# A change to a kernel

A Trainium2 kernel in raw Bass. Each change is traced through the code before it is run; then its result is given, and at the end why.

## The inputs

From the reference program:

~~~python
kernel_name = 'mk_recurrent_d1_jaxref_r2_e43003'
_drawn_inputs = setup_inputs
def setup_inputs(seed: int=0):
    np.random.seed(seed)
    _w = jnp.asarray
    def _L0_attn_setup():
        import jax, jax.numpy as jnp
        import numpy as np
        B, C, L = (64, 256, 2048)
        key = jax.random.key(seed)
        x = jax.random.normal(key, (B, C, L), dtype=jnp.float32)
        return {'x': x}
    _L0_attn_in = _L0_attn_setup()
    def _L0_ffn_setup():
        import jax, jax.numpy as jnp
        import numpy as np
        def sparsemax(z):
            E = z.shape[-1]
            z_sorted = -jnp.sort(-z, axis=-1)
            z_cum = jnp.cumsum(z_sorted, axis=-1)
            k = jnp.arange(1, E + 1, dtype=z.dtype)
            support = 1.0 + k * z_sorted > z_cum
            k_z = jnp.sum(support, axis=-1, keepdims=True)
            tau_sum = jnp.take_along_axis(z_cum, k_z.astype(jnp.int32) - 1, axis=-1)
            tau = (tau_sum - 1.0) / k_z.astype(z.dtype)
            return jnp.maximum(z - tau, 0.0)
        key = jax.random.key(seed)
        ks = jax.random.split(key, 6)
        B, S, D_IN, D_OUT, E, R = (8, 1024, 2048, 2048, 8, 16)
        x = jax.random.normal(ks[0], (B, S, D_IN), dtype=jnp.float32)
        W_base = jax.random.normal(ks[1], (D_OUT, D_IN), dtype=jnp.float32) * D_IN ** (-0.5)
        b_base = jax.random.normal(ks[2], (D_OUT,), dtype=jnp.float32) * 0.01
        W_router = jax.random.normal(ks[3], (E, D_IN), dtype=jnp.float32) * D_IN ** (-0.5)
        b_router = jnp.zeros((E,), dtype=jnp.float32)
        lora_A = jax.random.normal(ks[4], (E, D_IN, R), dtype=jnp.float32) * D_IN ** (-0.5)
        lora_B = jnp.zeros((E, R, D_OUT), dtype=jnp.float32)
        return {'x': x, 'W_base': W_base, 'b_base': b_base, 'W_router': W_router, 'b_router': b_router, 'lora_A': lora_A, 'lora_B': lora_B}
    _L0_ffn_in = _L0_ffn_setup()
    _d = {'L0_attn_x': _L0_attn_in['x'], 'L0_ffn_W_base': _L0_ffn_in['W_base'], 'L0_ffn_b_base': _L0_ffn_in['b_base'], 'L0_ffn_W_router': _L0_ffn_in['W_router'], 'L0_ffn_b_router': _L0_ffn_in['b_router'], 'L0_ffn_lora_A': _L0_ffn_in['lora_A'], 'L0_ffn_lora_B': _L0_ffn_in['lora_B']}
    _x0 = _d['L0_attn_x']
    _d['L0_attn_x'] = jax.random.normal(jax.random.fold_in(jax.random.key(seed), 1), (2, 2048, 2048), dtype=_x0.dtype)
    del _x0
    return _d
def setup_inputs(seed=0):
    import zlib
    import numpy as np
    out = dict(_drawn_inputs(seed))
    spreads = {'L0_ffn_b_router': (0.0, 0.658), 'L0_ffn_lora_B': (0.0, 0.1)}
    factors = {'L0_ffn_b_base': 8.0}
    for name, (base, spread) in spreads.items():
        noise = np.random.default_rng([zlib.crc32(name.encode()), seed]).standard_normal(out[name].shape)
        drawn = base * np.exp(spread * noise) if base else spread * noise
        out[name] = jnp.asarray(drawn.astype(out[name].dtype))
    for name, factor in factors.items():
        out[name] = (out[name] * factor).astype(out[name].dtype)
    return out
~~~

## The kernel

This version passes the check below. Parts that the changes do not touch are left out, as marked.

~~~python
def build(nc, x, W, b_base, Wr, b_router, lora_A, lora_B, out, g_dram):
    from contextlib import ExitStack
    import concourse.bass as bass
    from concourse import mybir
    F32, F16, BF16, U32 = mybir.dt.float32, mybir.dt.float16, mybir.dt.bfloat16, mybir.dt.uint32
    ALU = mybir.AluOpType
    ACT = mybir.ActivationFunctionType
    AX = mybir.AxisListType
    ds = bass.ds
    P = 128
    _, C, L = x.shape
    O = W.shape[0]
    E, _, R = lora_A.shape
    ER = E * R
    KB = L // P
    CH = 512
    NQ = L // CH
    BPQ = CH // P
    HALF = KB // 2
    PAIRS = C // P
    AUG = ER + E
    XS = 2.0 ** 8
    EPS = 1e-5
    AHEAD = 1
    EXP = 1 << 23
    B_PAIRS = 8
    B_STATS = PAIRS // B_PAIRS
    D_STEPS = B_PAIRS
    D_PAIRS = (PAIRS - B_PAIRS) // D_STEPS
    B_TILES = 2 * B_PAIRS
    WT = O // P
    IT_A, IT_R, IT_AT, IT_W = 0, 1, 2, 3
    ITEMS = IT_W + WT
    G_X0 = 0
    G_A = G_X0 + 4
    G_X1 = G_A + 4
    G_AT = G_X1 + 4
    G_W = G_AT + 4
    G_X2 = G_W + 4 * WT
    TB = G_X2 - 4 * 2
    HB = TB - 4
    PX = 8
    xr = x.rearrange("b c l -> (b c) l")
    outr = out.rearrange("b c l -> (b c) l")
    with ExitStack() as ctx:
        def sb(name, shape, dt):
            return ctx.enter_context(nc.sbuf_tensor(name, shape, dt))
        def sem(name):
            return ctx.enter_context(nc.semaphore(name))
        w_hi = sb("w_hi", [P, KB, O], F16)
        w_lo = sb("w_lo", [P, KB, O], F16)
        a_hi = sb("a_hi", [P, KB, AUG], F16)
        a_lo = sb("a_lo", [P, KB, AUG], F16)
        b_lora = sb("b_lora", [ER, O], F32)
        unscale = sb("unscale", [P, O], BF16)
        bias = sb("bias", [P, O], F32)
# ... lines 57 to 60 left out
        xc = sb("xc", [P, 2, CH], F32)
        zs = sb("zs", [P, 2, CH], F32)
        ident = sb("ident", [P, P], F32)
        mean = sb("mean", [P, 2, PAIRS + 1], F32)
        rs = sb("rs", [P, 2, PAIRS + 1], F32)
        rstd = sb("rstd", [P, 2, PAIRS + 1], F32)
        nmr = sb("nmr", [P, 2, PAIRS + 1], F32)
# ... lines 68 to 70 left out
        vare = sb("vare", [P, 2], F32)
        std = sb("std", [P, 2], F32)
        r2 = sb("r2", [P, 2], F32)
        l1 = sb("l1", [P, ITEMS], F32)
        eb = sb("eb", [P, ITEMS], U32)
        sc = sb("sc", [P, ITEMS], U32)
        us = sb("us", [P, ITEMS], U32)
# ... lines 78 to 92 left out
        sp_n = sb("sp_n", [P, 4], F32)
        work = sb("work", [P, 4 * L + 1024], F32)
        stage = [work[:, (2 + k) % 4 * L:((2 + k) % 4 + 1) * L] for k in range(4)]
        a_grouped = bias[:, :]
        diag = [work[:, 4 * L + k * CH:4 * L + (k + 1) * CH] for k in range(2)]
        acc = [work[:, n * L:(n + 1) * L] for n in range(2)]
        xp = [work[:, (2 + n) * L:(3 + n) * L] for n in range(2)]
# ... lines 100 to 106 left out
        zb = [ctx.enter_context(nc.psum_tensor(f"zb{k}", [P, CH], F32)) for k in range(4)]
        tp = [ctx.enter_context(nc.psum_tensor(f"tp{k}", [P, CH], F32)) for k in range(2)]
        hb = ctx.enter_context(nc.psum_tensor("hb", [P, CH], F32))
        hwb = ctx.enter_context(nc.psum_tensor("hwb", [P, CH], F32))
        s_const = sem("s_const")
        s_ident = sem("s_ident")
        s_x0 = sem("s_x0")
        s_item = [sem(f"s_item{k}") for k in range(4)]
        s_ag = sem("s_ag")
        s_l1 = sem("s_l1")
        s_scaled = sem("s_scaled")
        s_at = sem("s_at")
# ... lines 119 to 123 left out
        s_rowu = sem("s_rowu")
        s_var = sem("s_var")
        s_std = sem("s_std")
        s_rstd = sem("s_rstd")
        s_xc = [sem(f"s_xc{k}") for k in range(2)]
        s_xn = sem("s_xn")
        s_tp = sem("s_tp")
# ... lines 131 to 135 left out
        s_hwT = sem("s_hwT")
# ... lines 137 to 139 left out
        s_gst = [sem(f"s_gst{k}") for k in range(2)]
        s_xp = sem("s_xp")
        s_xnp = sem("s_xnp")
        s_acc = sem("s_acc")
# ... lines 144 to 150 left out
        TILES_D = 2 * D_PAIRS
# ... lines 152 to 161 left out
        UNITS = len(units)
# ... lines 163 to 167 left out
        def tile_of(i, t):
            return B_TILES + TILES_D * i + t, B_PAIRS + D_PAIRS * i + t // 2, t % 2
        def next_of(j, n):
            return (j, 1) if n == 0 else (j + 1, 0)
        def rows(n, j):
            return ds(j * P + n * C, P)
        def cols(q):
            return slice(q * CH, (q + 1) * CH)
        def unit_place(i, u):
# ... lines 177 to 181 left out
        block = ctx.enter_context(nc.Block())
        @block.sync
        def _(sp):
            raw0 = [bias[:, :], b_lora[:, :]]
            for n in range(2):
                sp.dma_start(raw0[n], xr[rows(n, 0), :]).then_inc(s_x0, 16)
            sp.dma_start(stage[IT_A].rearrange("p (e v) -> p e v", e=E),
                         lora_A.rearrange("e (p k) r -> p e (k r)", p=P)).then_inc(s_item[IT_A], 16)
            sp.dma_start(stage[IT_R][0:E, :], Wr).then_inc(s_item[IT_R], 16)
            def load_chunk(T, j, n, q, group=None):
                if group is not None:
                    sp.wait_ge(s_tp, group + 1)
                sp.dma_start(xc[:, q % 2, :], xr[rows(n, j), cols(q)]).then_inc(s_xc[q % 2], 16)
            def load_w(m):
                k = (IT_W + m) % 4
                sp.dma_start(stage[k], W[m * P:(m + 1) * P, :]).then_inc(s_item[k], 16)
            load_chunk(0, 0, 0, 0)
            load_chunk(0, 0, 0, 1)
            load_w(0)
            load_chunk(0, 0, 0, 2, G_X0)
            load_chunk(0, 0, 0, 3, G_X0 + 1)
            load_chunk(1, 0, 1, 0, G_X0 + 2)
            load_chunk(1, 0, 1, 1, G_X0 + 3)
            sp.wait_ge(s_ag, 1)
            load_w(1)
            sp.wait_ge(s_rt, 1)
            load_w(2)
            sp.wait_ge(s_var, 1)
            sp.dma_start(b_lora[:, :], lora_B.rearrange("e r o -> (e r) o")).then_inc(s_const, 16)
            sp.dma_start(bias_r[:, :], b_router.rearrange("(a e) -> a e", a=1).to_broadcast([P, E]))\
                .then_inc(s_const, 16)
            sp.wait_ge(s_tp, G_A + 4)
            sp.dma_start(bias[:, :], b_base.rearrange("(a o) -> a o", a=1).to_broadcast([P, O])).then_inc(s_const, 16)
            load_chunk(1, 0, 1, 2, G_X1)
            load_chunk(1, 0, 1, 3, G_X1 + 1)
            load_chunk(2, 1, 0, 0, G_X1 + 2)
            load_chunk(2, 1, 0, 1, G_X1 + 3)
            for m in range(3, WT):
                sp.wait_ge(s_tp, G_AT + 4 * (m - 2))
                load_w(m)
            def load_pair(p, order):
                if not isinstance(order, int) or order > 0:
                    sp.wait_ge(s_acc, AHEAD + order)
                for n in range(2):
                    sp.dma_start(xp[n], xr[rows(n, p), :]).then_inc(s_xp, 16)
            sp.wait_ge(s_tp, G_X2)
            load_pair(1, 0)
            load_chunk(2, 1, 0, 2, G_X2)
            load_chunk(2, 1, 0, 3, G_X2 + 1)
            load_pair(0, 1)
            with sp.Fori(1, B_PAIRS) as i:
                for n in range(2):
                    T = 2 * i + n
# ... lines 235 to 238 left out
            for k in range(2):
                sp.wait_ge(s_gst[k], AHEAD + 16 * B_TILES * 2)
            def load_unit(i, k, ahead=0):
                n, j, q, _ = unit_place(i, units[k])
                b = k % 2
                down = ahead * P
                sp.dma_start(xa[b], xr[down:, :][rows(n, j), cols(q)]).then_inc(s_fl[b], 16)
                sp.dma_start(xo[b], xr[down:, :][rows(1 - n, j), cols(q)]).then_inc(s_fl[b], 16)
                if units[k][0] == "early":
# ... lines 248 to 281 left out
        def _(pool):
            nc.gpsimd.memset(ident[:, :], 0.0).then_inc(s_ident, 1)
            nc.gpsimd.memset(ones[:, :], 1.0).then_inc(s_ident, 1)
            nc.gpsimd.memset(one8[:, :], 1.0).then_inc(s_ident, 1)
            for e in range(E):
                nc.gpsimd.memset(kio[:, e:e + 1], float(e + 1)).then_inc(s_ident, 1)
            for s in (s_hw, s_hwT, s_hwtp, s_z, s_acc, *s_gst, *s_out):
                nc.gpsimd.nop().then_inc(s, AHEAD)
            for tab in (mean, rs):
                nc.gpsimd.memset(tab[:, :, :], 0.0).then_inc(s_ident, 1)
            pool.wait_ge(s_ident, 5 + E)
            nc.gpsimd.affine_select(out=ident[:, :], in_=ident[:, :], compare_op=ALU.not_equal, fill=1.0,
                                    base=0, pattern=[[-1, P]], channel_multiplier=1).then_inc(s_ident, 1)
        IDENT = 6 + E
        def item_dst(w, a, m, q):
            if m >= IT_W:
                return w[:, 4 * q:4 * q + 4, (m - IT_W) * P:(m - IT_W + 1) * P]
            return a[:, 4 * q:4 * q + 4, 0:ER]
        def item_group(m):
            return G_AT if m == IT_AT else G_W + 4 * (m - IT_W)
        def x_group(T):
            return (G_X0, G_X1, G_X2)[T]
        @block.scalar
        def _(act):
            def row_sums(m):
                np_ = E if m == IT_R else P
                if m == IT_AT:
                    act.wait_ge(s_at, 1)
                else:
                    act.wait_ge(s_item[m % 4], 16 * (m // 4 + (m % 4 != IT_AT)))
                if m == IT_AT:
                    spare = a_lo[:, :, 0:ER]
                else:
                    at = (m - IT_W if m >= IT_W else WT - 1) * P
                    spare = w_lo[0:np_, :, at:at + P]
                nc.scalar.activation(spare, stage[m % 4][0:np_, :].rearrange("p (k c) -> p k c", k=KB), ACT.Abs,
                                     accum_out=l1[0:np_, m:m + 1]).then_inc(s_l1, 1)
            def root():
                nc.scalar.activation(std[:, :], vare[:, :], ACT.Sqrt).then_inc(s_std, 1)
            def evacuate(dst, bank, group):
                act.wait_ge(s_tp, group + 1)
                nc.scalar.activation(dst, tp[bank][:, :].rearrange("p (k r) -> p k r", k=4), ACT.Copy)\
                    .then_inc(s_hi, 1)
            def item_hi(m):
                for q in range(4):
                    evacuate(item_dst(w_hi, a_hi, m, q), q % 2, item_group(m) + q)
            def hi_part(n, q, group):
                evacuate(xt_hi[:, n, 4 * q:4 * q + 4, :], q % 2, group)
            def hwT_out(T, n):
                act.wait_ge(s_hwtp, AHEAD + T + 1)
                nc.scalar.activation(hwT[:, n, :], hwb[0:ER, 0:P], ACT.Copy).then_inc(s_hwT, 1)
            def silu(count, b):
                act.wait_ge(s_zb, count + 1)
                nc.scalar.activation(zs[:, b, :], zs[:, b, :], ACT.Silu).then_inc(s_g, 1)
            def store_g(count, b, n, j, q):
                act.wait_ge(s_g, count + 1)
                act.dma_start(g_dram[ds(j * P + n * B_PAIRS * P, P), cols(q)], zs[:, b, :]).then_inc(s_gst[b], 16)
            act.wait_ge(s_var, 1)
            root()
            row_sums(IT_R)
            act.wait_ge(s_rt, 1)
            nc.scalar.activation(a_hi[:, :, ER:AUG], hb[:, 0:P].rearrange("p (k e) -> p k e", e=E), ACT.Copy)\
                .then_inc(s_rhi, 1)
# ... lines 345 to 349 left out
            row_sums(IT_AT)
            item_hi(IT_AT)
            for m in range(IT_W, ITEMS):
                if m + 1 < ITEMS:
                    row_sums(m + 1)
                item_hi(m)
                c, place = divmod(m - IT_W - 4, 4)
                if c == 0 and place < 2:
                    hwT_out(place, place)
                if c >= 1 and place == 0:
                    for n in range(2):
                        silu(2 * (c - 1) + n, n)
                    for n in range(2):
                        store_g(2 * (c - 1) + n, n, n, 0, c - 1)
            def pair_root(order):
                act.wait_ge(s_var, order + 2)
                root()
            def pair_norm(order):
                act.wait_ge(s_rstd, order + 2)
                for n in range(2):
                    nc.scalar.activation(xp[n], xp[n], ACT.Identity, scale=r2[:, n:n + 1],
                                         bias=std[:, n:n + 1]).then_inc(s_xnp, 1)
            for n in range(2):
                silu(4 + n, n)
            for n in range(2):
                store_g(4 + n, n, n, 0, 2)
            pair_root(0)
            pair_norm(0)
            act.wait_ge(s_z, AHEAD + 7)
            for q in range(4):
                hi_part(0, q, G_X2 + q)
            for n in range(2):
                silu(6 + n, n)
            for n in range(2):
                store_g(6 + n, n, n, 0, 3)
            pair_root(1)
            pair_norm(1)
            with act.Fori(1, B_PAIRS) as i:
                for n in range(2):
                    T = 2 * i + n
                    p = B_STATS * i + n
                    def hi(q):
                        hi_part(1 - n, q, TB + 4 * (T + 1) + q)
                    pair_root(p)
                    pair_norm(p)
                    act.wait_ge(s_z, AHEAD + 4 * T)
                    hi(0)
                    hi(1)
# ... lines 398 to 407 left out
                    store_g(4 * T + 3, 1, n, i, 3)
            act.wait_ge(s_d, 1)
            nc.scalar.activation(ex[:, :], ex[:, :], ACT.Exp).then_inc(s_e, 1)
            def norm_unit(i, k):
# ... lines 412 to 435 left out
                    def norms(group):
                        for k in group:
                            norm_unit(i, k)
                    def hi(q):
                        hi_part(1 - n, q, TB + PX + 4 * (T + 1) + q)
# ... lines 441 to 457 left out
        def _(dve):
            v = nc.vector
            def row_stats(src):
                for n in range(2):
                    for q in range(NQ):
                        v.bn_stats(bn[:, n, q, :], src[n][:, cols(q)])
                dve.drain()
                for n in range(2):
                    v.bn_aggr(mv[:, n, :], bn[:, n, :, :])
                dve.drain()
                v.tensor_scalar(vare[:, :], mv[:, :, 1], EPS, None, ALU.add).then_inc(s_var, 1)
            def row_tables(j, count):
                dve.wait_ge(s_std, count)
                v.reciprocal(r2[:, :], std[:, :])
                dve.drain()
                v.scalar_tensor_tensor(out=std[:, :], in0=mv[:, :, 0], scalar=-1.0, in1=r2[:, :],
                                       op0=ALU.mult, op1=ALU.mult)
                v.tensor_copy(mean[:, :, ds(j, 1)].rearrange("p n a -> p (n a)"), mv[:, :, 0])
                v.tensor_scalar(rs[:, :, ds(j, 1)].rearrange("p n a -> p (n a)"), r2[:, :], XS, None, ALU.mult)
                v.tensor_copy(rstd[:, :, ds(j, 1)].rearrange("p n a -> p (n a)"), r2[:, :])
                dve.drain()
                v.tensor_copy(nmr[:, :, ds(j, 1)].rearrange("p n a -> p (n a)"), std[:, :]).then_inc(s_rstd, 1)
            def scale_item(m):
                np_ = E if m == IT_R else P
                one = slice(m, m + 1)
                dve.wait_ge(s_l1, {IT_R: 1, IT_W: 2, IT_AT: 3}.get(m, m))
                v.tensor_scalar(l1[0:np_, one], l1[0:np_, one], 2.0 ** -100, None, ALU.max)
                dve.drain()
                v.tensor_scalar(eb[0:np_, one], l1[0:np_, one].bitcast(U32), 0xFF * EXP, None, ALU.bitwise_and)
                dve.drain()
                v.tensor_scalar(sc[0:np_, one], eb[0:np_, one], -1.0, float((2 * 127 + 14) * EXP), ALU.mult, ALU.add)
                v.tensor_scalar(us[0:np_, one], eb[0:np_, one], float(-(14 + 8) * EXP), None, ALU.add)
                dve.drain()
                v.tensor_scalar(isc[0:np_, one], sc[0:np_, one].bitcast(F32), XS, None, ALU.mult)
                v.tensor_scalar(stage[m % 4][0:np_, :], stage[m % 4][0:np_, :], sc[0:np_, one].bitcast(F32), None,
                                ALU.mult).then_inc(s_scaled, 1)
            def norm_chunk(T, j, n, q):
                dve.wait_ge(s_xc[q % 2], 16 * (2 * T + q // 2 + 1))
                v.tensor_scalar(xc[:, q % 2, :], xc[:, q % 2, :], mean[:, n, ds(j, 1)], rs[:, n, ds(j, 1)],
                                ALU.subtract, ALU.mult).then_inc(s_xn, 1)
            def split(dst, hi, bank, count):
                dve.wait_ge(s_hi, count)
                v.tensor_tensor(dst, tp[bank][:, :].rearrange("p (k r) -> p k r", k=4), hi, ALU.subtract)\
                    .then_inc(s_lo, 1)
            def lo_part(n, q, count):
                split(xt_lo[:, n, 4 * q:4 * q + 4, :], xt_hi[:, n, 4 * q:4 * q + 4, :], q % 2, count)
            def item_lo(m):
                for q in range(4):
                    split(item_dst(w_lo, a_lo, m, q), item_dst(w_hi, a_hi, m, q), q % 2, item_group(m) + q + 1 - 4)
            def build_diag(slot, columns):
                for a, (col, np_) in enumerate(columns):
                    v.tensor_scalar(slot[0:np_, a * P:a * P + np_], ident[0:np_, 0:np_], col, None, ALU.mult)
                dve.drain()
                v.memset(sp_n[:, :], 0.0).then_inc(s_diag, 1)
            def build_rows(c):
                if c:
                    dve.wait_ge(s_row, 2 * c + 1)
                for k, table in enumerate((us[:, :].bitcast(F32), isc[:, :])):
                    build_diag(diag[k], [(table[:, IT_W + 4 * c + a:IT_W + 4 * c + a + 1], P) for a in range(4)])
            def read_rows(c):
                dve.wait_ge(s_row, 2 * c + 2)
                v.tensor_copy(unscale[:, cols(c)], hwb[:, :]).then_inc(s_rowu, 1)
                dve.wait_ge(s_row, 2 * c + 3)
                v.tensor_tensor(b_lora[:, cols(c)], b_lora[:, cols(c)], hb[:, :], ALU.mult).then_inc(s_rowu, 1)
            dve.wait_ge(s_x0, 32)
            row_stats([bias[:, :], b_lora[:, :]])
            dve.wait_ge(s_ident, IDENT)
            row_tables(0, 1)
            dve.drain()
            scale_item(IT_R)
            norm_chunk(0, 0, 0, 0)
            norm_chunk(0, 0, 0, 1)
            dve.wait_ge(s_item[IT_A], 16)
            v.tensor_copy(a_grouped.rearrange("p (k e r) -> p k e r", k=KB, e=E),
                          stage[IT_A].rearrange("p (e k r) -> p k e r", e=E, k=KB)).then_inc(s_ag, 1)
            dve.wait_ge(s_rhi, 1)
            v.tensor_tensor(a_lo[:, :, ER:AUG], hb[:, 0:P].rearrange("p (k e) -> p k e", e=E),
                            a_hi[:, :, ER:AUG], ALU.subtract).then_inc(s_rowu, 1)
            for q in range(4):
                lo_part(0, q, G_X0 + q + 1)
                if q < 2:
                    norm_chunk(0, 0, 0, q + 2)
            norm_chunk(1, 0, 1, 0)
            norm_chunk(1, 0, 1, 1)
            at = stage[IT_AT].rearrange("a (p k) -> a k p", k=KB)
            for q in range(4):
                dve.wait_ge(s_tp, G_A + q + 1)
                v.tensor_copy(at[:, 4 * q:4 * q + 4, :], tp[q % 2][:, :].rearrange("p (k o) -> p k o", k=4))\
                    .then_inc(s_lo, 1)
            dve.drain()
            v.memset(sp_n[:, :], 0.0).then_inc(s_at, 1)
            for q in range(4):
                lo_part(1, q, G_X1 + q + 1 - 4)
                if q < 2:
                    norm_chunk(1, 0, 1, q + 2)
            scale_item(IT_AT)
            scale_item(IT_W)
            dve.drain()
            build_diag(diag[0], [(us[:, IT_AT:IT_AT + 1].bitcast(F32), P), (us[0:E, IT_R:IT_R + 1].bitcast(F32), E)])
            item_lo(IT_AT)
            dve.wait_ge(s_row, 1)
            v.tensor_copy(unscale_aug[:, :], hb[:, 0:AUG]).then_inc(s_rowu, 1)
            dve.drain()
            def mix_h(T):
                dve.wait_ge(s_h, T + 1)
                dve.wait_ge(s_hwtp, AHEAD + T)
                v.tensor_tensor(haug[:, :], hb[:, 0:AUG], unscale_aug[:, :], ALU.mult)
                dve.drain()
                v.tensor_tensor(sp_z[:, :], haug[:, ER:AUG], bias_r[:, :], ALU.add)
                dve.drain()
                v.max(sp_s[:, :], sp_z[:, :])
                dve.drain()
                v.tensor_tensor_scan(sp_c[:, :], one8[:, :], sp_s[:, :], 0.0, ALU.mult, ALU.add)
                v.tensor_tensor(sp_k[:, :], sp_s[:, :], kio[:, :], ALU.mult)
                dve.drain()
                v.scalar_tensor_tensor(out=sp_u[:, :], in0=sp_k[:, :], scalar=1.0, in1=sp_c[:, :],
                                       op0=ALU.add, op1=ALU.is_gt, accum_out=sp_n[:, 0:1])
                dve.drain()
                v.scalar_tensor_tensor(out=sp_v[:, :], in0=sp_s[:, :], scalar=1.0, in1=sp_u[:, :],
                                       op0=ALU.mult, op1=ALU.mult, accum_out=sp_n[:, 1:2])
                v.reciprocal(sp_n[:, 2:3], sp_n[:, 0:1])
                dve.drain()
                v.tensor_scalar(sp_n[:, 3:4], sp_n[:, 1:2], -1.0, sp_n[:, 2:3], ALU.add, ALU.mult)
                dve.drain()
                v.tensor_scalar(sp_w[:, :], sp_z[:, :], sp_n[:, 3:4], 0.0, ALU.subtract, ALU.max)
                dve.drain()
                v.tensor_tensor(hw[:, :].rearrange("p (e r) -> p e r", e=E),
                                haug[:, 0:ER].rearrange("p (e r) -> p e r", e=E),
                                sp_w[:, :].rearrange("p (e a) -> p e a", a=1).to_broadcast([P, E, R]),
                                ALU.mult).then_inc(s_hw, 1)
            def z_out(chunks):
                for count, bank, q, b in chunks:
                    dve.wait_ge(s_z, AHEAD + count + 1)
                    v.tensor_tensor(zs[:, b, :], zb[bank][:, :], unscale[:, cols(q)], ALU.mult).then_inc(s_zused, 1)
                dve.drain()
                for count, bank, q, b in chunks:
                    v.tensor_tensor(zs[:, b, :], zs[:, b, :], bias[:, cols(q)], ALU.add).then_inc(s_zb, 1)
            def first_z_out(c):
                for n in range(2):
                    if c:
                        dve.wait_ge(s_gst[n], AHEAD + 16 * c)
                z_out([(2 * c + n, 2 * (c % 2) + n, c, n) for n in range(2)])
            def g_stored(T, q):
                dve.wait_ge(s_gst[q % 2], AHEAD + 16 * (2 * T + q // 2))
            dve.wait_ge(s_const, 48)
            for m in range(IT_W, ITEMS):
                c, place = divmod(m - IT_W - 4, 4)
                if m + 1 < ITEMS:
                    scale_item(m + 1)
                if place == 2:
                    dve.drain()
                    build_rows(c + 1)
                if c == 0 and place < 2:
                    mix_h(place)
                item_lo(m)
                if c >= 1 and place == 0:
                    first_z_out(c - 1)
                if place == 3:
                    read_rows(c + 1)
            first_z_out(2)
            dve.wait_ge(s_tp, G_X2)
            v.memset(acc[0], 0.0)
            v.memset(acc[1], 0.0)
            dve.drain()
            def pair_stats(p, order):
                dve.wait_ge(s_xp, 32 * order + 32)
                row_stats(xp)
                row_tables(p, order + 2)
            def pair_sums(order, half):
                part = slice(half * 1024, half * 1024 + 1024)
                if half == 0:
                    dve.wait_ge(s_xnp, 2 * order + 2)
                v.tensor_tensor(dtmp, xp[1][:, part], xp[0][:, part], ALU.subtract)
                dve.drain()
                v.tensor_tensor(xp[0][:, part], xp[0][:, part], dtmp, ALU.mult)
                v.tensor_tensor(xp[1][:, part], xp[1][:, part], dtmp, ALU.mult)
                dve.drain()
                v.tensor_tensor(acc[0][:, part], acc[0][:, part], xp[0][:, part], ALU.add)
                last = v.tensor_tensor(acc[1][:, part], acc[1][:, part], xp[1][:, part], ALU.subtract)
                if half == 1:
                    dve.drain()
                    v.memset(sp_v[:, :], 0.0).then_inc(s_acc, 1)
            pair_stats(1, 0)
            dve.drain()
            norm_chunk(2, 1, 0, 0)
            norm_chunk(2, 1, 0, 1)
            pair_sums(0, 0)
            lo_part(0, 0, HB + 4 * 2 + 1)
            norm_chunk(2, 1, 0, 2)
            lo_part(0, 1, HB + 4 * 2 + 2)
            norm_chunk(2, 1, 0, 3)
            pair_sums(0, 1)
            lo_part(0, 2, HB + 4 * 2 + 3)
            lo_part(0, 3, HB + 4 * 2 + 4)
            first_z_out(3)
            pair_stats(0, 1)
            pair_sums(1, 0)
            pair_sums(1, 1)
            with dve.Fori(1, B_PAIRS) as i:
                for n in range(2):
                    T = 2 * i + n
                    nj, nn = next_of(i, n)
                    p = B_STATS * i + n
                    def lo(q):
                        lo_part(nn, q, HB + 4 * (T + 1) + q + 1)
# ... lines 663 to 694 left out
            def p_row(g):
                dve.wait_ge(s_tp, TB + 4 * (B_TILES + 1) + g + 1)
                v.tensor_copy(prow[g // NQ][:, cols(g % NQ)], tp[g % 2][:, :]).then_inc(s_lo, 1)
# ... lines 698 to 734 left out
                    def lo(q):
                        lo_part(nn, q, HB + 4 * (T + 1) + q + 1)
# ... lines 737 to 755 left out
        def _(pe):
            mm = nc.tensor.matmul
            def transpose_group(bank, src, group):
                if not isinstance(group, int) or group >= 2:
                    pe.wait_ge(s_lo, group - 1)
                for a in range(4):
                    last = nc.tensor.transpose(tp[bank][:, a * P:(a + 1) * P], src[:, a * P:(a + 1) * P], ident[:, :])
                last.then_inc(s_tp, 1)
            def transpose_chunk(T, q, group):
                pe.wait_ge(s_xn, 4 * T + q + 1)
                transpose_group(q % 2, xc[:, q % 2, :], group)
            def passes(n, k):
                return ((xt_hi[:, n, k, :], 0), (xt_hi[:, n, k, :], 1), (xt_lo[:, n, k, :], 0))
            def hidden(n):
                for k in range(KB):
                    for a, (lhs, w) in enumerate(passes(n, k)):
                        last = mm(hb[:, 0:AUG], lhs, (a_hi, a_lo)[w][:, k, :], start=(k == 0 and a == 0),
                                  stop=(k == KB - 1 and a == 2))
                last.then_inc(s_h, 1)
            def base(bank, n, c, ks):
                for k in ks:
                    for a, (lhs, w) in enumerate(passes(n, k)):
                        mm(zb[bank][:, :], lhs, (w_hi, w_lo)[w][:, k, cols(c)], start=(k == 0 and a == 0), stop=False)
            def lora(bank, n, c):
                mm(zb[bank][:, :], hwT[:, n, :], b_lora[:, cols(c)], start=False, stop=True).then_inc(s_z, 1)
            def transpose_hw(T):
                pe.wait_ge(s_hw, AHEAD + T + 1)
                pe.wait_ge(s_hwT, AHEAD + T)
                nc.tensor.transpose(hwb[0:ER, 0:P], hw[:, :], ident[:, :]).then_inc(s_hwtp, 1)
            def item_group_pe(m, q):
                if q == 0:
                    pe.wait_ge(s_scaled, 2 if m == IT_AT else m - IT_W + 3)
                transpose_group(q % 2, stage[m % 4][:, 4 * q * P:4 * (q + 1) * P], item_group(m) + q)
            def make_rows(c):
                for k, bank in enumerate((hwb, hb)):
                    pe.wait_ge(s_diag, 2 + 2 * c + k)
                    mm(bank[:, :], ones[:, :], diag[k], start=True, stop=True).then_inc(s_row, 1)
            pe.wait_ge(s_ident, IDENT)
            pe.wait_ge(s_scaled, 1)
            for k in range(KB):
                last = nc.tensor.transpose(hb[:, k * E:(k + 1) * E], stage[IT_R][0:E, k * P:(k + 1) * P],
                                           ident[0:E, 0:E])
            last.then_inc(s_rt, 1)
            for q in range(4):
                transpose_chunk(0, q, G_X0 + q)
            pe.wait_ge(s_ag, 1)
            for q in range(4):
                transpose_group(q % 2, a_grouped[:, 4 * q * P:4 * (q + 1) * P], G_A + q)
            for q in range(4):
                transpose_chunk(1, q, G_X1 + q)
            for q in range(4):
                item_group_pe(IT_AT, q)
            pe.wait_ge(s_diag, 1)
            pe.wait_ge(s_rowu, 1)
            mm(hb[:, 0:ER], ones[:, :], diag[0][:, 0:ER], start=True, stop=True)
            mm(hb[:, ER:AUG], ones[0:E, :], diag[0][0:E, P:P + E], start=True, stop=True).then_inc(s_row, 1)
            for m in range(IT_W, IT_W + 4):
                for q in range(4):
                    item_group_pe(m, q)
            pe.wait_ge(s_rowu, 2)
            make_rows(0)
            pe.wait_ge(s_rowu, 4)
            hidden(0)
            for c in range(NQ - 1):
                banks = [2 * (c % 2) + n for n in range(2)]
                if c == 2:
                    pe.wait_ge(s_zused, 2)
                for place in range(4):
                    for q in range(4):
                        item_group_pe(IT_W + 4 * (c + 1) + place, q)
                        for n in range(2):
                            base(banks[n], n, c, [4 * place + q])
                    if c == 0 and place < 2:
                        transpose_hw(place)
                        if place == 0:
                            hidden(1)
                if c == 0:
                    pe.wait_ge(s_hwT, AHEAD + 2)
                make_rows(c + 1)
                pe.wait_ge(s_rowu, 2 + 2 * (c + 1))
                for n in range(2):
                    lora(banks[n], n, c)
            pe.wait_ge(s_rowu, 2 + 2 * NQ)
            pe.wait_ge(s_zused, 4)
            base(2, 0, 3, range(KB))
            lora(2, 0, 3)
# ... lines 842 to 845 left out
            def tile(T, n, px):
                def next_chunk(q):
                    transpose_chunk(T + 1, q, TB + px + 4 * (T + 1) + q)
                def bank_free(c):
                    pe.wait_ge(s_zused, 4 * T + c - 3)
                pe.wait_ge(s_lo, TB + px + 4 * T + 4)
                pe.wait_ge(s_hw, AHEAD + T)
                hidden(n)
# ... lines 854 to 889 left out
def kernel(L0_attn_x, L0_ffn_W_base, L0_ffn_b_base, L0_ffn_W_router, L0_ffn_b_router, L0_ffn_lora_A, L0_ffn_lora_B):
# ... lines 891 to 900 left out
    args = [nc.dram_tensor(k, a.shape, mybir.dt.from_np(a.dtype), kind="ExternalInput").ap() for k, a in ins.items()]
    shape = ins["in_x"].shape
    out = nc.dram_tensor("out_0", shape, mybir.dt.float32, kind="ExternalOutput").ap()
    g_dram = nc.dram_tensor("g_early", (shape[1], shape[2]), mybir.dt.float32, kind="Internal").ap()
# ... lines 905 to 908 left out
~~~

## The check

Each version is built for the chip and then run in the instruction-level simulator with its race detector on. The run must end, and the outputs must be finite and agree with the reference within bounds. A version can fail by a data race, a semaphore race, a deadlock, NaN or inf, wrong values, a read of memory that it has not written, or a refusal by the build. The simulator fills memory that was never written with NaN and refuses most reads of bytes that still belong to an earlier tile.

## Change 1, to the kernel above

~~~diff
--- before.py
+++ after.py
@@ -71,7 +71,7 @@
         vare = sb("vare", [P, 2], F32)
         std = sb("std", [P, 2], F32)
         r2 = sb("r2", [P, 2], F32)
-        l1 = sb("l1", [P, ITEMS], F32)
+        l1 = sb("l1", [P, 2, ITEMS], F32)
         eb = sb("eb", [P, ITEMS], U32)
         sc = sb("sc", [P, ITEMS], U32)
         us = sb("us", [P, ITEMS], U32)
@@ -93,7 +93,7 @@
         sp_n = sb("sp_n", [P, 4], F32)
         work = sb("work", [P, 4 * L + 1024], F32)
         stage = [work[:, (2 + k) % 4 * L:((2 + k) % 4 + 1) * L] for k in range(4)]
-        a_grouped = bias[:, :]
+        a_grouped, *raw0 = [w_hi[:, 2 * k:2 * k + 2, :].rearrange("p k o -> p (k o)").bitcast(F32) for k in range(3)]
         diag = [work[:, 4 * L + k * CH:4 * L + (k + 1) * CH] for k in range(2)]
         acc = [work[:, n * L:(n + 1) * L] for n in range(2)]
         xp = [work[:, (2 + n) * L:(3 + n) * L] for n in range(2)]
@@ -109,6 +109,7 @@
         hb = ctx.enter_context(nc.psum_tensor("hb", [P, CH], F32))
         hwb = ctx.enter_context(nc.psum_tensor("hwb", [P, CH], F32))
         s_const = sem("s_const")
+        s_bias = sem("s_bias")
         s_ident = sem("s_ident")
         s_x0 = sem("s_x0")
         s_item = [sem(f"s_item{k}") for k in range(4)]
@@ -182,7 +183,6 @@
         block = ctx.enter_context(nc.Block())
         @block.sync
         def _(sp):
-            raw0 = [bias[:, :], b_lora[:, :]]
             for n in range(2):
                 sp.dma_start(raw0[n], xr[rows(n, 0), :]).then_inc(s_x0, 16)
             sp.dma_start(stage[IT_A].rearrange("p (e v) -> p e v", e=E),
@@ -195,37 +195,29 @@
             def load_w(m):
                 k = (IT_W + m) % 4
                 sp.dma_start(stage[k], W[m * P:(m + 1) * P, :]).then_inc(s_item[k], 16)
-            load_chunk(0, 0, 0, 0)
-            load_chunk(0, 0, 0, 1)
             load_w(0)
-            load_chunk(0, 0, 0, 2, G_X0)
-            load_chunk(0, 0, 0, 3, G_X0 + 1)
-            load_chunk(1, 0, 1, 0, G_X0 + 2)
-            load_chunk(1, 0, 1, 1, G_X0 + 3)
             sp.wait_ge(s_ag, 1)
             load_w(1)
             sp.wait_ge(s_rt, 1)
             load_w(2)
-            sp.wait_ge(s_var, 1)
             sp.dma_start(b_lora[:, :], lora_B.rearrange("e r o -> (e r) o")).then_inc(s_const, 16)
             sp.dma_start(bias_r[:, :], b_router.rearrange("(a e) -> a e", a=1).to_broadcast([P, E]))\
                 .then_inc(s_const, 16)
-            sp.wait_ge(s_tp, G_A + 4)
-            sp.dma_start(bias[:, :], b_base.rearrange("(a o) -> a o", a=1).to_broadcast([P, O])).then_inc(s_const, 16)
-            load_chunk(1, 0, 1, 2, G_X1)
-            load_chunk(1, 0, 1, 3, G_X1 + 1)
-            load_chunk(2, 1, 0, 0, G_X1 + 2)
-            load_chunk(2, 1, 0, 1, G_X1 + 3)
             for m in range(3, WT):
                 sp.wait_ge(s_tp, G_AT + 4 * (m - 2))
                 load_w(m)
+                if m == 4:
+                    sp.dma_start(bias[:, :], b_base.rearrange("(a o) -> a o", a=1).to_broadcast([P, O]))\
+                        .then_inc(s_bias, 16)
+                    for q in range(2):
+                        load_chunk(2, 1, 0, q)
             def load_pair(p, order):
-                if not isinstance(order, int) or order > 0:
-                    sp.wait_ge(s_acc, AHEAD + order)
+                sp.wait_ge(s_acc, AHEAD + order)
                 for n in range(2):
                     sp.dma_start(xp[n], xr[rows(n, p), :]).then_inc(s_xp, 16)
-            sp.wait_ge(s_tp, G_X2)
-            load_pair(1, 0)
+            for n in range(2):
+                sp.wait_ge(s_tp, G_X2 - 4 * (2 - n))
+                sp.dma_start(xp[n], xr[rows(n, 1), :]).then_inc(s_xp, 16)
             load_chunk(2, 1, 0, 2, G_X2)
             load_chunk(2, 1, 0, 3, G_X2 + 1)
             load_pair(0, 1)
@@ -303,19 +295,22 @@
             return (G_X0, G_X1, G_X2)[T]
         @block.scalar
         def _(act):
-            def row_sums(m):
+            def row_sums(m, halves=(0, 1)):
                 np_ = E if m == IT_R else P
-                if m == IT_AT:
-                    act.wait_ge(s_at, 1)
-                else:
-                    act.wait_ge(s_item[m % 4], 16 * (m // 4 + (m % 4 != IT_AT)))
-                if m == IT_AT:
-                    spare = a_lo[:, :, 0:ER]
-                else:
-                    at = (m - IT_W if m >= IT_W else WT - 1) * P
-                    spare = w_lo[0:np_, :, at:at + P]
-                nc.scalar.activation(spare, stage[m % 4][0:np_, :].rearrange("p (k c) -> p k c", k=KB), ACT.Abs,
-                                     accum_out=l1[0:np_, m:m + 1]).then_inc(s_l1, 1)
+                if 0 in halves:
+                    if m == IT_AT:
+                        act.wait_ge(s_at, 1)
+                    else:
+                        act.wait_ge(s_item[m % 4], 16 * (m // 4 + (m % 4 != IT_AT)))
+                for h in halves:
+                    part = slice(h * HALF, (h + 1) * HALF)
+                    if m == IT_AT:
+                        spare = a_lo[:, part, 0:ER]
+                    else:
+                        at = (m - IT_W if m >= IT_W else WT - 1) * P
+                        spare = w_lo[0:np_, part, at:at + P]
+                    nc.scalar.activation(spare, stage[m % 4][0:np_, :].rearrange("p (k c) -> p k c", k=KB)[:, part, :],
+                                         ACT.Abs, accum_out=l1[0:np_, h, m:m + 1]).then_inc(s_l1, 1)
             def root():
                 nc.scalar.activation(std[:, :], vare[:, :], ACT.Sqrt).then_inc(s_std, 1)
             def evacuate(dst, bank, group):
@@ -325,6 +320,8 @@
             def item_hi(m):
                 for q in range(4):
                     evacuate(item_dst(w_hi, a_hi, m, q), q % 2, item_group(m) + q)
+                    if q % 2 == 1 and m + 2 < ITEMS:
+                        row_sums(m + 2, (q // 2,))
             def hi_part(n, q, group):
                 evacuate(xt_hi[:, n, 4 * q:4 * q + 4, :], q % 2, group)
             def hwT_out(T, n):
@@ -350,8 +347,6 @@
             row_sums(IT_AT)
             item_hi(IT_AT)
             for m in range(IT_W, ITEMS):
-                if m + 1 < ITEMS:
-                    row_sums(m + 1)
                 item_hi(m)
                 c, place = divmod(m - IT_W - 4, 4)
                 if c == 0 and place < 2:
@@ -361,29 +356,27 @@
                         silu(2 * (c - 1) + n, n)
                     for n in range(2):
                         store_g(2 * (c - 1) + n, n, n, 0, c - 1)
-            def pair_root(order):
-                act.wait_ge(s_var, order + 2)
+            def pair_root(p):
+                act.wait_ge(s_var, p + 1)
                 root()
-            def pair_norm(order):
-                act.wait_ge(s_rstd, order + 2)
+            def pair_norm(order, scale=r2, offset=std):
                 for n in range(2):
-                    nc.scalar.activation(xp[n], xp[n], ACT.Identity, scale=r2[:, n:n + 1],
-                                         bias=std[:, n:n + 1]).then_inc(s_xnp, 1)
+                    nc.scalar.activation(xp[n], xp[n], ACT.Identity, scale=scale[:, n:n + 1],
+                                         bias=offset[:, n:n + 1]).then_inc(s_xnp, 1)
+            pair_root(1)
             for n in range(2):
                 silu(4 + n, n)
-            for n in range(2):
                 store_g(4 + n, n, n, 0, 2)
-            pair_root(0)
+            act.wait_ge(s_rstd, 2)
             pair_norm(0)
             act.wait_ge(s_z, AHEAD + 7)
             for q in range(4):
                 hi_part(0, q, G_X2 + q)
             for n in range(2):
                 silu(6 + n, n)
-            for n in range(2):
                 store_g(6 + n, n, n, 0, 3)
-            pair_root(1)
-            pair_norm(1)
+            act.wait_ge(s_xp, 64)
+            pair_norm(1, rstd[:, :, 0], nmr[:, :, 0])
             with act.Fori(1, B_PAIRS) as i:
                 for n in range(2):
                     T = 2 * i + n
@@ -391,6 +384,7 @@
                     def hi(q):
                         hi_part(1 - n, q, TB + 4 * (T + 1) + q)
                     pair_root(p)
+                    act.wait_ge(s_rstd, p + 1)
                     pair_norm(p)
                     act.wait_ge(s_z, AHEAD + 4 * T)
                     hi(0)
@@ -477,22 +471,31 @@
                 v.tensor_copy(rstd[:, :, ds(j, 1)].rearrange("p n a -> p (n a)"), r2[:, :])
                 dve.drain()
                 v.tensor_copy(nmr[:, :, ds(j, 1)].rearrange("p n a -> p (n a)"), std[:, :]).then_inc(s_rstd, 1)
-            def scale_item(m):
+            def scale_of(m):
                 np_ = E if m == IT_R else P
                 one = slice(m, m + 1)
-                dve.wait_ge(s_l1, {IT_R: 1, IT_W: 2, IT_AT: 3}.get(m, m))
-                v.tensor_scalar(l1[0:np_, one], l1[0:np_, one], 2.0 ** -100, None, ALU.max)
-                dve.drain()
-                v.tensor_scalar(eb[0:np_, one], l1[0:np_, one].bitcast(U32), 0xFF * EXP, None, ALU.bitwise_and)
+                dve.wait_ge(s_l1, 2 * {IT_R: 1, IT_W: 2, IT_AT: 3}.get(m, m))
+                v.tensor_scalar(l1[0:np_, 0, one], l1[0:np_, 0, one], l1[0:np_, 1, one], 2.0 ** -100, ALU.add, ALU.max)
+                dve.drain()
+                v.tensor_scalar(eb[0:np_, one], l1[0:np_, 0, one].bitcast(U32), 0xFF * EXP, None, ALU.bitwise_and)
                 dve.drain()
                 v.tensor_scalar(sc[0:np_, one], eb[0:np_, one], -1.0, float((2 * 127 + 14) * EXP), ALU.mult, ALU.add)
                 v.tensor_scalar(us[0:np_, one], eb[0:np_, one], float(-(14 + 8) * EXP), None, ALU.add)
                 dve.drain()
                 v.tensor_scalar(isc[0:np_, one], sc[0:np_, one].bitcast(F32), XS, None, ALU.mult)
-                v.tensor_scalar(stage[m % 4][0:np_, :], stage[m % 4][0:np_, :], sc[0:np_, one].bitcast(F32), None,
-                                ALU.mult).then_inc(s_scaled, 1)
+            def scale_half(m, h):
+                np_ = E if m == IT_R else P
+                half = stage[m % 4][0:np_, h * L // 2:(h + 1) * L // 2]
+                v.tensor_scalar(half, half, sc[0:np_, m:m + 1].bitcast(F32), None, ALU.mult).then_inc(s_scaled, 1)
+            def scale_item(m):
+                scale_of(m)
+                scale_half(m, 0)
+                scale_half(m, 1)
+            def norm_raw(n, q):
+                v.tensor_scalar(xc[:, q % 2, :], raw0[n][:, cols(q)], mean[:, n, 0:1], rs[:, n, 0:1],
+                                ALU.subtract, ALU.mult).then_inc(s_xn, 1)
             def norm_chunk(T, j, n, q):
-                dve.wait_ge(s_xc[q % 2], 16 * (2 * T + q // 2 + 1))
+                dve.wait_ge(s_xc[q % 2], 16 * (2 * (T - 2) + q // 2 + 1))
                 v.tensor_scalar(xc[:, q % 2, :], xc[:, q % 2, :], mean[:, n, ds(j, 1)], rs[:, n, ds(j, 1)],
                                 ALU.subtract, ALU.mult).then_inc(s_xn, 1)
             def split(dst, hi, bank, count):
@@ -501,9 +504,14 @@
                     .then_inc(s_lo, 1)
             def lo_part(n, q, count):
                 split(xt_lo[:, n, 4 * q:4 * q + 4, :], xt_hi[:, n, 4 * q:4 * q + 4, :], q % 2, count)
-            def item_lo(m):
+            def item_lo(m, between):
                 for q in range(4):
                     split(item_dst(w_lo, a_lo, m, q), item_dst(w_hi, a_hi, m, q), q % 2, item_group(m) + q + 1 - 4)
+                    if q < 3 and m + 1 < ITEMS:
+                        scale_of(m + 1) if q == 0 else scale_half(m + 1, q - 1)
+                    for slot, work_, *args in between:
+                        if slot == q:
+                            work_(*args)
             def build_diag(slot, columns):
                 for a, (col, np_) in enumerate(columns):
                     v.tensor_scalar(slot[0:np_, a * P:a * P + np_], ident[0:np_, 0:np_], col, None, ALU.mult)
@@ -520,13 +528,13 @@
                 dve.wait_ge(s_row, 2 * c + 3)
                 v.tensor_tensor(b_lora[:, cols(c)], b_lora[:, cols(c)], hb[:, :], ALU.mult).then_inc(s_rowu, 1)
             dve.wait_ge(s_x0, 32)
-            row_stats([bias[:, :], b_lora[:, :]])
+            row_stats(raw0)
             dve.wait_ge(s_ident, IDENT)
             row_tables(0, 1)
             dve.drain()
             scale_item(IT_R)
-            norm_chunk(0, 0, 0, 0)
-            norm_chunk(0, 0, 0, 1)
+            norm_raw(0, 0)
+            norm_raw(0, 1)
             dve.wait_ge(s_item[IT_A], 16)
             v.tensor_copy(a_grouped.rearrange("p (k e r) -> p k e r", k=KB, e=E),
                           stage[IT_A].rearrange("p (e k r) -> p k e r", e=E, k=KB)).then_inc(s_ag, 1)
@@ -536,9 +544,9 @@
             for q in range(4):
                 lo_part(0, q, G_X0 + q + 1)
                 if q < 2:
-                    norm_chunk(0, 0, 0, q + 2)
-            norm_chunk(1, 0, 1, 0)
-            norm_chunk(1, 0, 1, 1)
+                    norm_raw(0, q + 2)
+            norm_raw(1, 0)
+            norm_raw(1, 1)
             at = stage[IT_AT].rearrange("a (p k) -> a k p", k=KB)
             for q in range(4):
                 dve.wait_ge(s_tp, G_A + q + 1)
@@ -549,12 +557,11 @@
             for q in range(4):
                 lo_part(1, q, G_X1 + q + 1 - 4)
                 if q < 2:
-                    norm_chunk(1, 0, 1, q + 2)
+                    norm_raw(1, q + 2)
             scale_item(IT_AT)
-            scale_item(IT_W)
             dve.drain()
             build_diag(diag[0], [(us[:, IT_AT:IT_AT + 1].bitcast(F32), P), (us[0:E, IT_R:IT_R + 1].bitcast(F32), E)])
-            item_lo(IT_AT)
+            item_lo(IT_AT, [])
             dve.wait_ge(s_row, 1)
             v.tensor_copy(unscale_aug[:, :], hb[:, 0:AUG]).then_inc(s_rowu, 1)
             dve.drain()
@@ -592,37 +599,31 @@
                 dve.drain()
                 for count, bank, q, b in chunks:
                     v.tensor_tensor(zs[:, b, :], zs[:, b, :], bias[:, cols(q)], ALU.add).then_inc(s_zb, 1)
-            def first_z_out(c):
-                for n in range(2):
-                    if c:
-                        dve.wait_ge(s_gst[n], AHEAD + 16 * c)
-                z_out([(2 * c + n, 2 * (c % 2) + n, c, n) for n in range(2)])
+            def first_z_out(c, n):
+                if c == 0 and n == 0:
+                    dve.wait_ge(s_bias, 16)
+                if c:
+                    dve.wait_ge(s_gst[n], AHEAD + 16 * c)
+                z_out([(2 * c + n, 2 * (c % 2) + n, c, n)])
             def g_stored(T, q):
                 dve.wait_ge(s_gst[q % 2], AHEAD + 16 * (2 * T + q // 2))
-            dve.wait_ge(s_const, 48)
+            dve.wait_ge(s_const, 32)
             for m in range(IT_W, ITEMS):
                 c, place = divmod(m - IT_W - 4, 4)
-                if m + 1 < ITEMS:
-                    scale_item(m + 1)
+                between = []
+                if c == 0 and place < 2:
+                    between.append((1, mix_h, place))
+                if c >= 1 and place < 2:
+                    between.append((1, first_z_out, c - 1, place))
                 if place == 2:
-                    dve.drain()
-                    build_rows(c + 1)
-                if c == 0 and place < 2:
-                    mix_h(place)
-                item_lo(m)
-                if c >= 1 and place == 0:
-                    first_z_out(c - 1)
+                    between.append((3, build_rows, c + 1))
                 if place == 3:
-                    read_rows(c + 1)
-            first_z_out(2)
-            dve.wait_ge(s_tp, G_X2)
-            v.memset(acc[0], 0.0)
-            v.memset(acc[1], 0.0)
-            dve.drain()
+                    between.append((3, read_rows, c + 1))
+                item_lo(m, between)
             def pair_stats(p, order):
                 dve.wait_ge(s_xp, 32 * order + 32)
                 row_stats(xp)
-                row_tables(p, order + 2)
+                row_tables(p, p + 1)
             def pair_sums(order, half):
                 part = slice(half * 1024, half * 1024 + 1024)
                 if half == 0:
@@ -641,6 +642,12 @@
             dve.drain()
             norm_chunk(2, 1, 0, 0)
             norm_chunk(2, 1, 0, 1)
+            first_z_out(2, 0)
+            first_z_out(2, 1)
+            dve.wait_ge(s_tp, G_X2)
+            v.memset(acc[0], 0.0)
+            v.memset(acc[1], 0.0)
+            dve.drain()
             pair_sums(0, 0)
             lo_part(0, 0, HB + 4 * 2 + 1)
             norm_chunk(2, 1, 0, 2)
@@ -649,8 +656,8 @@
             pair_sums(0, 1)
             lo_part(0, 2, HB + 4 * 2 + 3)
             lo_part(0, 3, HB + 4 * 2 + 4)
-            first_z_out(3)
-            pair_stats(0, 1)
+            first_z_out(3, 0)
+            first_z_out(3, 1)
             pair_sums(1, 0)
             pair_sums(1, 1)
             with dve.Fori(1, B_PAIRS) as i:
@@ -784,14 +791,14 @@
                 nc.tensor.transpose(hwb[0:ER, 0:P], hw[:, :], ident[:, :]).then_inc(s_hwtp, 1)
             def item_group_pe(m, q):
                 if q == 0:
-                    pe.wait_ge(s_scaled, 2 if m == IT_AT else m - IT_W + 3)
+                    pe.wait_ge(s_scaled, 4 if m == IT_AT else 2 * (m - IT_W + 3))
                 transpose_group(q % 2, stage[m % 4][:, 4 * q * P:4 * (q + 1) * P], item_group(m) + q)
             def make_rows(c):
                 for k, bank in enumerate((hwb, hb)):
                     pe.wait_ge(s_diag, 2 + 2 * c + k)
                     mm(bank[:, :], ones[:, :], diag[k], start=True, stop=True).then_inc(s_row, 1)
             pe.wait_ge(s_ident, IDENT)
-            pe.wait_ge(s_scaled, 1)
+            pe.wait_ge(s_scaled, 2)
             for k in range(KB):
                 last = nc.tensor.transpose(hb[:, k * E:(k + 1) * E], stage[IT_R][0:E, k * P:(k + 1) * P],
                                            ident[0:E, 0:E])
@@ -825,14 +832,14 @@
                         item_group_pe(IT_W + 4 * (c + 1) + place, q)
                         for n in range(2):
                             base(banks[n], n, c, [4 * place + q])
+                        if place == 3 and q == 1:
+                            if c == 0:
+                                pe.wait_ge(s_hwT, AHEAD + 2)
+                            make_rows(c + 1)
                     if c == 0 and place < 2:
                         transpose_hw(place)
                         if place == 0:
                             hidden(1)
-                if c == 0:
-                    pe.wait_ge(s_hwT, AHEAD + 2)
-                make_rows(c + 1)
-                pe.wait_ge(s_rowu, 2 + 2 * (c + 1))
                 for n in range(2):
                     lora(banks[n], n, c)
             pe.wait_ge(s_rowu, 2 + 2 * NQ)
~~~

### Trace

1. The hunks in order.
- `l1` becomes `[P, 2, ITEMS]`, 76 bytes more per partition. `a_grouped` and the two `raw0` move into `w_hi` as F32 views of k rows 0-1, 2-3 and 4-5. `s_bias` is new.
- Sync: `raw0` is no longer local. The chunk loads for tiles 0 and 1 go, as do the waits on `s_var` and `G_A + 4`. The bias load and two tile-2 chunk loads move to `m == 4`. The first pair load is split by `s_tp`.
- Scalar: `row_sums` works in halves and moves into `item_hi` for item m+2. `pair_root` and `pair_norm` counts change, and pair 0 reuses table column 0.
- Vector: scaling becomes `scale_of` and two `scale_half`. `norm_raw` is new. `item_lo` gets a `between` list. `first_z_out` takes `(c, n)`. The memsets of `acc` move later, and the second statistics of pair 0 go.
- Tensor: `s_scaled` counts double, `make_rows(c + 1)` moves to place 3, q 1, and one `s_rowu` wait goes.

2. The views. `w_hi[:, 2 * k:2 * k + 2, :]` is 2 x 2048 F16 = 8192 bytes, which is 2048 F32. Do later writes to `w_hi` overtake readers? The first is `item_hi(IT_W)`, whose `evacuate` waits `s_tp` at G_W + 1 = 17. PE reaches group 16 only after the A groups (4-7), the X1 groups and `s_scaled` 6. DVE issues that scaling after `norm_raw(1, 3)`, whose `s_xn` PE also waited on. Readers of all three views precede the write.

3. `norm_raw` writes `xc[:, q % 2, :]` with no load wait. For q = 2 it follows `lo_part(0, 0, G_X0 + 1)`, which waits `s_hi` 1. ACT raised that after `s_tp` 1, so PE had finished group 0's read of `xc[0]`. The later trips match: (1, 0) and (1, 1) follow `s_hi` 4, and (1, 2) follows `s_hi` 5. The tile-2 loads at `m == 4` wait `s_tp` G_AT + 8 = 20, past every X1 transpose. The `s_xc` wait for T = 2, q = 0 is 16, the first load on that semaphore. These counts fit.

4. `load_w` and the pair load. With WT = 16, G_X2 = 16 + 64 = 80. `xp[0]` is `stage[0]`, last used by W13 (item 16), transposed by `s_tp` 72 = G_X2 - 8. `xp[1]` is `stage[1]`, last used by W14, transposed by 76. The two waits are exactly these values.

5. Halved sums and scaling. ACT order gives R 2, W0 4, AT 6, W1 8, provided the W0 call in the omitted lines 345-349 keeps its place. `scale_of` waits 2, 4, 6, then 2m, and m = 4 (W1) gives 8. Scaling gives R 2, AT 4, W0 6, and PE waits 2, 4 and 2(m - IT_W + 3) = 6. W0 is scaled inside `item_lo(IT_AT)`, where q = 0 to 2 call `scale_of` and both halves. The l1 instruction takes a [P, 1] pointer and one immediate, a form the Trainium skill's account of VectorE scalar operands permits. `isc` is written without a closing drain, but `build_rows` reads it only after the drain in its first `build_diag`.

6. The removed `pe.wait_ge(s_rowu, 2 + 2 * (c + 1))`. Could `lora(.., 1)` read an unscaled `b_lora`? Before it, PE waits in `make_rows(2)` for `s_diag` 6, raised by `build_rows(2)`. DVE runs that after `read_rows(1)`, with a drain before the increment. For c = 0 the earlier wait on 4 already covers `read_rows(0)`, and c = 2 goes through `s_diag` 8. The order survives.

7. Does `make_rows(c + 1)` at place 3, q 1 wait on something behind it? `build_rows(c + 1)` runs in slot 3 of the place-2 item, whose transposes PE has already issued. No cycle arises there.

8. The new positions of `first_z_out`. DVE: `if c >= 1 and place < 2: between.append((1, first_z_out, c - 1, place))`. For m = IT_W + 8 = 11, c = 1 and place = 0, so `first_z_out(0, 0)` runs after the q = 1 split of item 11. For m = 12, place = 1, so `first_z_out(0, 1)` runs after the q = 1 split of item 12. Each call passes one chunk to `z_out` and raises `s_zb` once. The old call raised it twice, within item 11.

9. What does ACT expect? The unaltered block after `item_hi(m)` is `if c >= 1 and place == 0:` followed by `silu(2 * (c - 1) + n, n)` for n = 0 and 1. At m = 11 this is `silu(0, 0)`, waiting `s_zb` 1, then `silu(1, 1)`, waiting `s_zb` 2. Both sit before ACT's `item_hi(12)`.

10. Can DVE reach the second increment while ACT is there? In `item_lo(12)`, the q = 0 split first waits `s_hi` at `item_group(12) + 0 + 1 - 4`. `item_group(12)` = 16 + 4 x 9 = 52, so the count is 49. Evacuations finished before ACT's block: X0 4, X1 4, AT 4, and W0 to W8 9 x 4 = 36, in total 48. Number 49 is the first `evacuate` of `item_hi(12)`, behind `silu(1, 1)` in ACT's program. So ACT waits for `s_zb` 2, DVE for `s_hi` 49, and each is raised only by the other's later instruction.

11. Could an extra increment open the cycle? The AHEAD list is `(s_hw, s_hwT, s_hwtp, s_z, s_acc, *s_gst, *s_out)`: neither `s_zb` nor `s_hi` is in it. The visible producer of `s_zb` is `z_out`, and at this point only `first_z_out(0, 0)` has run. `s_hi` rises in `evacuate` on ACT alone. ScalarE and VectorE queues are strict FIFO by the Trainium skill's tensor engine page, and a wait in an engine's stream holds what follows it, so ACT cannot take `item_hi(12)` first.

12. Does `first_z_out(0, 0)` itself get through? It needs `s_z` AHEAD + 1 from `lora(0, 0, 0)`, issued after place 3 of c = 0, before PE touches item 11; `s_bias` 16 comes from the load at `m == 4`. So `s_zb` 1 arrives and `silu(0, 0)` runs. The halt is at the next instruction.

13. Compare `mix_h`. At c = 0 it runs in slot 1 of the place-0 item, and ACT's `hwT_out(0, 0)` comes after that same item's `item_hi`. All four evacuations are then available to DVE, so this pairing closes.

14. The tail. `pair_root(1)` waits `s_var` 2, `row_tables(1, 2)` waits `s_std` 2, and pair p in the loop uses p + 1 throughout. The counts agree in the printed lines; omitted loop lines are not judged. The stall in step 10 comes earlier anyway.

15. Weighing: no race or unwritten read was found ahead of item 12. The ACT/DVE cycle at items 11 and 12 depends on no timing, since both programs are straight-line and each wait is short by one increment. The forecast is that the run stops there, with PE soon starved as well.

Verdict before the run: it deadlocks (chance of passing: 3 in 100).

### Result

The version deadlocked.

~~~text
DeadlockException: Deadlock detected!
simulate(): machine quiescent with 43 timeline(s) still parked — deadlock:
  core 0 I-1600: parked on SemWait { wait: SyncWait { sync_type: semaphore, id: 125, ant_name: Some("s_hi"), wait_mode: sem_ge_imm, wait_value: Some(49), wait_reg: None }, receive_overhead_ns: 7 }
  core 0 I-3233: parked on SemWait { wait: SyncWait { sync_type: semaphore, id: 126, ant_name: Some("s_lo"), wait_mode: sem_ge_imm, wait_value: Some(53), wait_reg: None }, receive_overhead_ns: 29 }
~~~

## Trying a fix

Step 10 found it: the message's `s_hi` wait for 49 is the first split of `item_lo(12)`. The `s_lo` wait for 53 fits PE's group 54, starved behind it. ACT's `silu` and `store_g` must follow DVE's one-chunk-per-item schedule.

~~~diff
--- before.py
+++ after.py
@@ -352,9 +352,7 @@
                 if c == 0 and place < 2:
                     hwT_out(place, place)
-                if c >= 1 and place == 0:
-                    for n in range(2):
-                        silu(2 * (c - 1) + n, n)
-                    for n in range(2):
-                        store_g(2 * (c - 1) + n, n, n, 0, c - 1)
+                if c >= 1 and place < 2:
+                    silu(2 * (c - 1) + place, place)
+                    store_g(2 * (c - 1) + place, place, place, 0, c - 1)
             def pair_root(p):
                 act.wait_ge(s_var, p + 1)
~~~

At items 11, 12, 15 and 16 ACT now waits for `s_zb` 1 to 4, each raised in slot 1 of the item whose evacuations ACT has just issued. The `s_g` and `s_gst` counts keep their order, and the tail's chunks 4 to 7 match. The remaining risk is a second fault past item 12, above all in left-out loop lines that depend on the new `s_xc` counts. Chance of passing: 88 in 100.

The patched version passed the check.

The run confirms that the patched version passes the whole check, left-out loop lines included, in the simulator; it was not run on a chip. The patch cures the fault: each `silu` in the item loop now waits on a chunk that Vector produces in the same item. It gives up no part of the change, only Scalar's pairing of two `silu` calls before two stores. By the code, running both `first_z_out` calls at place 0 would also mend it (not run), but would undo their spread.

## Why change 1 failed

The deciding rule comes from the code: a wait cannot end when its only producer stands, in program order, behind another wait that itself needs an increment placed after the first. Before the change, one `first_z_out(c - 1)` at place 0 raised `s_zb` twice within one item, which matched Scalar's two waits there. A chip would hang too, since its engines synchronise only through semaphores (not run).

The trace in hindsight. The forecast was right. Steps 8 to 10 decided it, and they hold.

Step 15's remark on PE also fits the message. The patched version, which changes only this Scalar block, supports the closures in steps 2 to 7 for the simulator. Step 5 assumed that the W0 sums keep their place in left-out lines, and step 14 left the omitted loop lines unjudged; neither bears on the cycle.

To carry over. When a change moves increments or waits on one in-order engine and leaves their partners on another where they were, as when a producer's calls are spread over loop iterations, write out both programs around that place and check that no waits form a cycle in which each needs an increment placed behind the next. A wait whose increment stands behind another engine's wait is harmless if that other wait can end without it.
